# A change to a kernel

A Trainium2 kernel in Tile for eight cores. Each change is traced through the code before it is run; then its result is given, and at the end why.

## The inputs

From the reference program:

~~~python
kernel_name = 'mk_macaron_d1_jaxref_r4_042ac3'
~~~

The reference program's inputs, by name, type and shape, before any split over the cores:

~~~text
L0_attn_x: bfloat16 [8, 1024, 256]
L0_attn_Wq: bfloat16 [256, 256]
L0_attn_bq: bfloat16 [256]
L0_attn_Wk: bfloat16 [256, 64]
L0_attn_bk: bfloat16 [64]
L0_attn_Wv: bfloat16 [256, 64]
L0_attn_bv: bfloat16 [64]
L0_attn_Wc: bfloat16 [64, 64]
L0_attn_We: bfloat16 [64, 64]
L0_attn_Wo: bfloat16 [256, 256]
L0_attn_bo: bfloat16 [256]
L0_attn_gamma: bfloat16 [256]
L0_attn_beta: bfloat16 [256]
L0_ffn_W_r: bfloat16 [256, 256]
L0_ffn_W_k: bfloat16 [256, 256]
L0_ffn_W_v: bfloat16 [256, 256]
L0_ffn_mu_r: bfloat16 [256]
L0_ffn_mu_k: bfloat16 [256]
~~~

## The kernel

This version passes the check below. Parts that the changes do not touch are left out, as marked.

~~~python
import numpy as np
import ml_dtypes
from contextlib import ExitStack
from concourse import bass, mybir
from concourse.libnrt import PhysicalAddress, get_dma_mask_from_physical, logical_to_physical_core_id
AF = mybir.ActivationFunctionType
OP = mybir.AluOpType
BF = mybir.dt.bfloat16
F32 = mybir.dt.float32
SEG1 = [2, 2, 2, 2]
SEG2 = [2, 2, 2, 1, 1]
SEG3 = [1, 1, 2, 1, 1, 1, 1]
VPEN = 0.1
STEPBIAS = 3.0
NEAR = 0.05
SEED, JIT, ROUNDS = 255131, 0.03, 18
LN_EPS = 1e-5
EPS = 1e-6
NEG = -1e30
PEMASK = (0,)
def input_shard_spec():
    return {"L0_attn_x": (("core_a", "core_b", "hbm"), None, None)}
def _consts():
    k = np.arange(128)
    ident = np.eye(128, dtype=np.float32)
    tri = (np.arange(64)[None, :] >= (k % 64)[:, None]).astype(np.float32)
    mneg = np.where(tri > 0, 0.0, NEG)
    blk = np.tile((k[:, None] // 16 == np.arange(8)[None, :]).astype(np.float32), (1, 4))
    par = ((k[:, None] // 16) % 2 == np.arange(2)[None, :]).astype(np.float32)
    return np.concatenate([ident, tri, blk, par, mneg], axis=1).astype(ml_dtypes.bfloat16)
class Bank:
    def __init__(self, shape, dt):
        self.shape, self.dt, self.t, self.left, self.users, self.slot = shape, dt, None, 0, 0, None
class Op:
    def __init__(self, alts, deps, banks, bias):
        self.alts, self.deps, self.banks, self.bias = alts, deps, banks, bias
        self.succ, self.prio, self.end, self.eng, self.ready_at = [], 0.0, None, None, None
def _ranges(seg):
    return [(sum(seg[:i]), n) for i, n in enumerate(seg)]
class Graph:
    LAT = 0.2
    def __init__(self):
        self.ops, self.writers, self.readers = [], {}, {}
        self.avail = {}
        self.bias = 0.0
    def add(self, alts, r=(), w=()):
        deps, banks, t0 = set(), [], 0.0
        for k in r:
            deps.update(self.writers.get(k, ()))
            t0 = max(t0, self.avail.get(k, 0.0))
        for k in w:
            deps.update(self.writers.get(k, ()))
            deps.update(self.readers.get(k, ()))
        op = Op(alts, deps, [], self.bias)
        op.t0 = t0
        deps.discard(op)
        for k in list(r) + list(w):
            b = k[0] if isinstance(k, tuple) else k
            if isinstance(b, Bank) and b not in op.banks:
                op.banks.append(b)
                b.left += 1
                b.users += 1
        for k in r:
            self.readers.setdefault(k, []).append(op)
        for k in w:
            self.writers.setdefault(k, []).append(op)
        for d in deps:
            d.succ.append(op)
        self.ops.append(op)
        return op
    def lag(self, d, e):
        return 0.0 if d == e == "T" else 0.13 if d == e else self.LAT
    def forward(self, rank):
        free, slots, busy = dict(self.free), [0.0] * 8, [None] * 8
        left, slot_of = {}, {}
        npend = [len(op.deps) for op in self.ops]
        end, eng, at = [0.0] * len(self.ops), [None] * len(self.ops), {}
        ready = [op for op in self.ops if not op.deps]
        seq, span = [], 0.0
        while ready:
            cands, lo = [], 1e9
            nfree = [slots[i] for i in range(8) if busy[i] is None]
            nfree.sort()
            for op in ready:
                ts = 0.0
                n = sum(b not in slot_of for b in op.banks)
                if n:
                    if len(nfree) < n:
                        continue
                    ts = nfree[n - 1] + self.LAT
                if op.i not in at:
                    at[op.i] = [max([op.t0] + [end[d.i] + self.lag(eng[d.i], e) for d in op.deps]) for e, _, _ in op.alts]
                best = None
                for a, (e, c, _) in enumerate(op.alts):
                    t = max(free.get(e, 0.0), at[op.i][a], ts)
                    sc = t + c + (VPEN if e == "V" else 0.0)
                    if best is None or sc < best[0] - 1e-9:
                        best = (sc, t, a)
                cands.append((best[1], op, best[2]))
                lo = min(lo, best[1])
            assert cands, "PSUM deadlock"
            t, op, a = max((c for c in cands if c[0] <= lo + NEAR), key=lambda c: rank[c[1].i])
            e, c, _ = op.alts[a]
            ready.remove(op)
            opened = {}
            for b in [b for b in op.banks if b not in slot_of]:
                j = min((j for j in range(8) if busy[j] is None), key=lambda j: slots[j])
                busy[j], slot_of[b], opened[b], left[b] = b, j, j, b.users
            seq.append((op, a, t, opened, t - free.get(e, 0.0)))
            end[op.i], eng[op.i] = t + c, e
            free[e] = t + c
            span = max(span, t + c)
            for b in op.banks:
                left[b] -= 1
                slots[slot_of[b]] = max(slots[slot_of[b]], t + c)
                if not left[b]:
                    busy[slot_of[b]] = None
            for s in op.succ:
                npend[s.i] -= 1
                if not npend[s.i]:
                    ready.append(s)
        assert len(seq) == len(self.ops)
        return span, seq
    def backward(self, seq):
        free, npend, start = {}, [len(op.succ) for op in self.ops], [0.0] * len(self.ops)
        alt, pos = {}, {}
        for op, a, t, _, _ in seq:
            alt[op.i], pos[op.i] = op.alts[a][:2], t
        ready = [op for op in self.ops if not op.succ]
        while ready:
            cands = []
            for op in ready:
                e, c = alt[op.i]
                t = max([free.get(e, 0.0)] + [start[s.i] + self.lag(e, alt[s.i][0]) for s in op.succ])
                cands.append((t, op))
            lo = min(c[0] for c in cands)
            t, op = max((c for c in cands if c[0] <= lo + NEAR), key=lambda c: pos[c[1].i])
            e, c = alt[op.i]
            ready.remove(op)
            start[op.i] = free[e] = t + c
            for d in op.deps:
                npend[d.i] -= 1
                if not npend[d.i]:
                    ready.append(d)
        return start
    def schedule(self, alloc, keep_busy):
        for i, op in enumerate(self.ops):
            op.i = i
        for op in reversed(self.ops):
            op.prio = min(a[1] for a in op.alts) + max([s.prio + self.LAT for s in op.succ], default=0.0)
        rnd = np.random.RandomState(SEED)
        rank = [op.prio + op.bias for op in self.ops]
        best = None
        for it in range(ROUNDS):
            span, seq = self.forward(rank)
            if best is None or span < best[0]:
                best = (span, seq)
            if it % 6 == 5:
                span, seq = best
            rank = [x + JIT * (it % 6) * rnd.uniform(-1, 1) for x in self.backward(seq)]
        span, seq = best
        print("predicted", span)
        for op, a, t, opened, gap in seq:
            e, c, fn = op.alts[a]
            for b, j in opened.items():
                b.slot = j
                b.t = alloc(b)
            if e == "T" and gap > 0.25:
                for b in opened:
                    if b.dt == F32 and b.shape[0] == 128:
                        keep_busy(b, gap - 0.1)
                        break
            fn()
            op.end, op.eng = t + c, e
def cV(cols, k=1, ptr=0):
    return (cols / 0.96 / k + 65 + 60 * ptr) / 1e3
def cA(cols, psum=True, ap=0):
    return (cols / 1.2 + (50 if psum else 93) + 93 * ap) / 1e3
def cG(cols, cyc=2):
    return (cols * cyc / 1.4 + 185) / 1e3
def cT(cols, n=1):
    return n * max(cols * 0.5, 27) / 1e3
def kernel(tc, ins, outs):
    nc = tc.nc
    V, A, G, T = nc.vector, nc.scalar, nc.gpsimd, nc.tensor
    I = {k.replace("L0_attn_", "").replace("L0_", ""): v for k, v in ins.items()}
    out = outs[0]
    cst = nc.inline_tensor(_consts(), name="consts")
    with ExitStack() as es:
        W = es.enter_context(tc.sbuf_pool(name="w", bufs=1))
        PS = es.enter_context(tc.psum_pool(name="ps", bufs=1))
        gr = Graph()
        cnt = [0]
        def sb(shape, dt=BF):
            cnt[0] += 1
            return W.tile(shape, dt, name=f"t{cnt[0]}")
        def ps(shape, dt=F32):
            return Bank(shape, dt)
        def alloc(b):
            return PS.tile(b.shape, b.dt, tag=f"b{b.slot}", bufs=1, name=f"b{b.slot}")
        def keep_busy(b, gap):
            d = " ".join("abcde"[:len(b.shape) - 1])
            o = b.t[:].rearrange(f"p {d} -> p ({d})")
            n = min(256, int(np.prod(b.shape[1:])))
            for _ in range(int(gap * 1e3 / (n * 0.45))):
                T.matmul(o[:, 0:n], ident, ones[:, 0:n], start=True, stop=True, skip_group_check=True)
        neg1 = W.tile([128, 1], F32, name="neg1")
        V.memset(neg1[:], -1.0)
        ones = W.tile([128, 256], BF, name="ones")
        V.memset(ones[:], 1.0)
        warm = W.tile([128, 1], F32, name="warm")
        A.activation(warm[:], neg1[:], AF.Exp)
        xall = W.tile([128, 8, 256], BF, name="xall")
        cs = W.tile([128, 128 + 64 + 32 + 2 + 64], BF, name="cs")
        n0 = 2
        NS = len(SEG3)
        nc.sync.dma_start(out=xall[:, 0:n0], in_=I["x"][0, 0:128 * n0, :].rearrange("(c p) d -> p c d", p=128))
        nc.sync.dma_start(out=cs[:], in_=cst[:, :])
        muv = W.tile([128, 2, 2], BF, name="muv")
        G.dma_start(out=muv[:, 1], in_=I["ffn_mu_k"].rearrange("(j r) -> r j", j=2))
        wn = {}
        def load(n, e):
            t = W.tile([128, 2, 256], BF, name=n)
            e.dma_start(out=t[:], in_=I[n].rearrange("(o p) c -> p o c", p=128))
            wn[n] = t
            return t
# ... lines 227 to 231 left out
        wc = W.tile([64, 64], BF, name="wc")
        we = W.tile([64, 64], BF, name="we")
        nc.sync.dma_start(out=wc[:], in_=I["Wc"][:, :])
        nc.sync.dma_start(out=we[:], in_=I["We"][:, :])
        wkv_n = W.tile([128, 2, 2, 64], BF, name="wkv_n")
        nc.sync.dma_start(out=wkv_n[:, 0], in_=I["Wk"].rearrange("(o p) c -> p o c", p=128))
        nc.sync.dma_start(out=wkv_n[:, 1], in_=I["Wv"].rearrange("(o p) c -> p o c", p=128))
        bkv = W.tile([64, 2], BF, name="bkv")
# ... lines 240 to 242 left out
        rz = W.tile([128, 256], BF, name="rz")
# ... lines 244 to 248 left out
        wo = W.tile([128, 2, 256], BF, name="wo")
        bc = {}
        def load_row(n):
            bc[n] = W.tile([128, 256], BF, name=n)
            nc.sync.dma_start(out=bc[n][:], in_=I[n].rearrange("(o c) -> o c", o=1).to_broadcast([128, 256]))
        load_row("bo")
        for j in range(2):
            nc.sync.dma_start(out=wo[:, j, :], in_=I["Wo"].rearrange("(g j r) c -> j g r c", g=4, j=2)[j])
        load_row("beta")
        load_row("gamma")
        ident = cs[:, 0:128]
        tri = cs[:, 128:192]
        mneg = cs[:, 226:290]
        blk = cs[:, 192:224]
        par = W.tile([128, 2], F32, name="par")
        epsb = W.tile([128, 1], F32, name="epsb")
        V.memset(epsb[:], EPS)
        xT1 = W.tile([128, 2, 1025], BF, name="xT1")
        xT3 = W.tile([128, 2, 1025], BF, name="xT3")
        V.memset(xT1[:, :, 0:1], 0.0)
        V.memset(xT3[:, :, 0:1], 0.0)
        v1 = W.tile([128, 8, 4, 17], BF, name="v1")
        G.memset(v1[:, :, :, 16:17], 1.0)
        v1bd = W.tile([128, 16, 4, 2, 17], BF, name="v1bd")
        bz = W.tile([128, 192], BF, name="bz")
        G.memset(bz[:], 0.0)
        G.memset(bz[64:65, 64:192], 1.0)
        nhalf = W.tile([128, 2], F32, name="nhalf")
        G.memset(nhalf[:], -0.5)
        x1all = W.tile([128, 8, 256], BF, name="x1all")
        x2all = W.tile([128, 8, 256], BF, name="x2all")
        yall = W.tile([128, 8, 256], BF, name="yall")
        kft = W.tile([128, 8, 128], BF, name="kft")
        every = [W.tile([128, 8, 256 * SEG3[i]], BF, name=f"every{i}") for i in range(NS)]
        gr.avail.update({"cs": 3.45, "ffn_W_k": 3.1, "ffn_W_r": 3.85, "mu1": 4.0, "mu0": 4.1, "ffn_W_v": 5.6,
                         **{("x", i): 5.25 if i >= n0 else 2.62 for i in range(8)}, "wc": 5.8, "we": 5.9, "wkv": 6.5,
                         "bkv0": 8.0, "wq": 8.5, "rz0": 9.5, "bo": 10.0, "wo": 11.0, "beta": 11.6, "gamma": 12.2,
                         "late": 8.0})
        gr.free = {"V": 0.4, "A": 2.5, "G": 2.2}
        b9 = ps([128, 512])
        def wake():
            for _ in range(6):
                T.matmul(b9.t[:], ones[:, 0:128], ones[:].unsqueeze(1).to_broadcast([128, 2, 256]), start=True, stop=True)
        gr.add([("T", 3.4, wake)], [], [b9])
        vec = W.tile([128, 2, 2], F32, name="vec")
        omu = W.tile([128, 2, 2], F32, name="omu")
        gr.add([("V", 0.1, lambda: V.tensor_copy(par[:], cs[:, 224:226]))], ["cs"], ["par"])
        for i in (1, 0):
            gr.add([("V", 0.07, lambda i=i: V.tensor_copy(vec[:, i], muv[:, i]))], [f"mu{i}"], [f"vec{i}"])
            gr.add([("V", 0.07, lambda i=i: V.tensor_scalar(omu[:, i], muv[:, i], -1.0, 1.0, OP.mult, OP.add))],
                   [f"mu{i}"], [f"omu{i}"])
        mix = {}
        def prep_w(n, off):
            b = ps([128, 2, 256], BF)
            def tr():
                for ct in range(2):
                    for dt in range(2):
                        T.transpose(b.t[:, ct, dt * 128:(dt + 1) * 128], wn[n][:, dt, ct * 128:(ct + 1) * 128], ident)
# ... lines 307 to 309 left out
                gr.add([("V", cV(512), lambda: V.tensor_scalar_mul(wt[:], b.t[:], 0.25)),
                        ("A", cA(512), lambda: A.mul(wt[:], b.t[:], 0.25))], [b], [n + "T"])
# ... lines 312 to 316 left out
                    gr.add([("V", cV(256, 1, 1), lambda wt=wt, sc=sc, ct=ct: V.tensor_scalar_mul(
                                wt[:, ct], b.t[:, ct], sc[:, off, ct:ct + 1])),
                            ("A", cA(256, True, 1), lambda wt=wt, sc=sc, ct=ct: A.activation(
                                wt[:, ct], b.t[:, ct], AF.Copy, scale=sc[:, off, ct:ct + 1]))],
                           [b, f"vec{off}" if wt is wa else f"omu{off}"], [n + "T"])
# ... lines 322 to 326 left out
        def tr_attn():
            T.transpose(b1.t[:, 0, 0:64], wc[:], ident[0:64, 0:64])
            for kv in range(2):
                for o in range(2):
                    T.transpose(b1.t[:, 1 + 2 * kv + o, :], wkv_n[:, kv, o, :], ident)
        tsb = sb([64, 5, 128])
        gr.add([("T", cT(128, 5), tr_attn)], ["wc", "wkv", "cs"], [b1])
        def cp_attn():
            A.copy(tsb[:, 0, 0:64], b1.t[:, 0, 0:64])
            A.copy(tsb[:, 1:5, :], b1.t[:, 1:5, :])
# ... lines 337 to 341 left out
        gr.add([("V", cV(128), lambda: V.tensor_copy(
            mrep[:], b2.t[:].rearrange("i (g f) -> i g f", g=4).unsqueeze(2).to_broadcast([64, 4, 2, 16])))], [b2], ["mrep"])
        gr.add([("V", cV(64), lambda: V.tensor_copy(mm1[:], b2.t[:]))], [b2], ["mm1"])
# ... lines 345 to 347 left out
        def mm_kv():
            for o in range(2):
                T.matmul(b3.t[:, o, 0:128], tsb[:, 1 + o, :], mrf, start=True, stop=True)
                T.matmul(b3.t[:, o, 128:192], tsb[:, 3 + o, :], mm1[:], start=True, stop=True)
        gr.add([("T", cT(384), mm_kv)], ["tsb", "mrep", "mm1"], [b3])
        gr.add([("V", cV(256), lambda: V.tensor_copy(wkk[:], b3.t[:, :, 0:128]))], [b3], ["wkk"])
        gr.add([("V", cV(128), lambda: V.tensor_copy(wvv[:], b3.t[:, :, 128:192]))], [b3], ["wvv"])
        bvc = sb([64, 2, 128])
        for i in range(2):
            gr.add([("V", cV(128), lambda i=i: V.tensor_copy(bvc[:, i], bkv[:, i:i + 1].to_broadcast([64, 128])))],
                   ["bkv0"], [("bvc", i)])
        b4 = ps([128, 192])
        def mm_b():
            T.matmul(b4.t[:, 0:64], bvc[:, 1], mm1[:], start=True, stop=True)
            T.matmul(b4.t[:, 64:192], bvc[:, 0], mrf, start=True, stop=True)
        gr.add([("T", cT(96, 2), mm_b)], [("bvc", 0), ("bvc", 1), "mm1", "mrep"], [b4])
        bvh = sb([128, 192])
        def cp_b():
            V.tensor_copy(bvh[:], b4.t[:])
            V.tensor_copy(bz[0:1], bvh[0:1])
            V.tensor_tensor(bz[32:33], b4.t[32:33], bvh[32:33], OP.subtract)
# ... lines 369 to 373 left out
            gr.add([("G", cG(256, 1), lambda wqo=wqo, wqi=wqi: G.tensor_copy(wqo, wqi)),
                    ("V", cV(256, 2), lambda wqo=wqo, wqi=wqi: V.tensor_copy(wqo, wqi)),
                    ("A", cA(256, False), lambda wqo=wqo, wqi=wqi: A.copy(wqo, wqi))], ["wq"], ["wqp"])
        woc, cms, cmn, junk = sb([128, 3, 256]), sb([128, 3], F32), sb([128, 3], F32), sb([128, 256])
        wsrc = [(wo[:, 0], "wo"), (wo[:, 1], "wo"), (bc["bo"][:], "bo")]
        for i, (src, key) in enumerate(wsrc):
            gr.add([("A", cA(256, False, 1), lambda i=i, src=src: A.activation(junk[:], src, AF.Copy, accum_out=cms[:, i:i + 1])),
                    ("V", 0.34, lambda i=i, src=src: V.tensor_reduce(cms[:, i:i + 1], src, mybir.AxisListType.X, OP.add))],
                   [key], [(cms.name, i)])
            gr.add([("V", 0.067, lambda i=i: V.tensor_scalar_mul(cmn[:, i:i + 1], cms[:, i:i + 1], -1.0 / 256)),
                    ("G", 0.18, lambda i=i: G.tensor_scalar_mul(cmn[:, i:i + 1], cms[:, i:i + 1], -1.0 / 256))],
                   [(cms.name, i)], [(cmn.name, i)])
            gr.add([("V", cV(256, 4, 1), lambda i=i, src=src: V.tensor_scalar_add(woc[:, i], src, cmn[:, i:i + 1])),
                    ("A", cA(256, False, 1), lambda i=i, src=src: A.activation(woc[:, i], src, AF.Identity, bias=cmn[:, i:i + 1]))],
                   [(cmn.name, i), key], ["woc" if i < 2 else "boc"])
        def stats(src, keys, NC, psum=None):
            st, mv, rs = sb([128, NC, 6], F32), sb([128, NC, 2], F32), sb([128, NC], F32)
            for c in range(NC):
# ... lines 392 to 396 left out
            gr.add([("V", 0.067, lambda: V.tensor_scalar_add(ve[:], mv[:, :, 1], LN_EPS)),
                    ("G", 0.2, lambda: G.tensor_scalar_add(ve[:], mv[:, :, 1], LN_EPS))], vk, [ve.name])
            gr.add([("G", 0.35 + 0.16 * NC, lambda: G.tensor_tensor(rs[:], ve[:], nhalf[:, 0:NC], OP.pow))],
                   [ve.name], [rs.name])
            return mv, rs
        def ln(src, keys, NC):
            mv, rs = stats(src, keys, NC)
            xn = sb([128, NC, 256])
            for c in range(NC):
                gr.add([("V", cV(256, 4, 2), lambda c=c: V.tensor_scalar(
                    xn[:, c], src()[:, c], mv[:, c, 0:1], rs[:, c:c + 1], OP.subtract, OP.mult)),
                        ("G", 0.95, lambda c=c: G.tensor_scalar(
                            xn[:, c], src()[:, c], mv[:, c, 0:1], rs[:, c:c + 1], OP.subtract, OP.mult))],
                    [keys[c], rs.name, (mv.name, c)], [(xn.name, c)])
            return xn
        def to_chan(xn, dst, dkey, NC):
            b = ps([128, 2, 128 * NC], BF)
            def tr(c):
                for o in range(2):
                    T.transpose(b.t[:, o, c * 128:(c + 1) * 128], xn[:, c, o * 128:(o + 1) * 128], ident)
            for c in range(NC):
                gr.add([("T", cT(256), lambda c=c: tr(c))], [(xn.name, c), "cs"], [(b, c)])
            gr.add([("A", cA(256 * NC), lambda: A.copy(dst, b.t[:])),
                    ("V", cV(256 * NC), lambda: V.tensor_copy(dst, b.t[:]))], [(b, c) for c in range(NC)], [dkey])
        def ffn(src, sk, xT, xTk, tile0, NC, prev, dstall, dk):
# ... lines 422 to 424 left out
            def x():
                return src[:, tile0:tile0 + NC]
# ... lines 427 to 433 left out
            def mk():
                wa, wb = mix["ffn_W_k"]
                for dt in range(2):
                    n = 0
                    for o in range(2):
                        for w, sh in ((wa, 1), (wb, 0)):
                            T.matmul(kb.t[:, dt], w[:, o, dt * 128:(dt + 1) * 128], xT[:, o, t0 + sh:t0 + sh + N],
                                     start=n == 0, stop=n == 3)
                            n += 1
            gr.add([("T", cT(1024 * NC), mk)], xk + ["ffn_W_kT"], [kb])
            gr.add([("A", cA(256 * NC), lambda: A.activation(kr[:], kb.t[:], AF.Relu)),
                    ("V", cV(256 * NC), lambda: V.tensor_scalar_max(kr[:], kb.t[:], 0.0))], [kb], [kr.name])
            gr.add([("V", cV(256 * NC, 2), lambda: V.tensor_tensor(k2[:], kr[:], kr[:], OP.mult)),
                    ("A", cA(256 * NC, False), lambda: A.activation(k2[:], kr[:], AF.Square)),
                    ("G", cG(256 * NC), lambda: G.tensor_tensor(k2[:], kr[:], kr[:], OP.mult))], [kr.name], [k2.name])
            def mr():
                wa, wb = mix["ffn_W_r"]
                for c in range(NC):
                    n = 0
                    for o in range(2):
                        for w, sh in ((wa, 1), (wb, 0)):
                            T.matmul(rb.t[:, c], xT[:, o, t0 + c * 128 + sh:t0 + c * 128 + sh + 128], w[:, o],
                                     start=n == 0, stop=n == 3)
                            n += 1
            gr.add([("T", cT(1024 * NC), mr)], xk + ["ffn_W_rT"], [rb])
            gr.add([("A", cA(256 * NC), lambda: A.activation(th[:], rb.t[:], AF.Tanh, scale=0.5))], [rb], [th.name])
            def mvv():
                for c in range(NC):
                    for dt in range(2):
                        T.matmul(vb.t[:, c], k2[:, dt, c * 128:(c + 1) * 128], mix["ffn_W_v"][:, dt],
                                 start=dt == 0, stop=dt == 1)
            gr.add([("T", cT(512 * NC), mvv)], [k2.name, "ffn_W_vT"], [vb])
            gr.add([("V", cV(256 * NC), lambda: V.scalar_tensor_tensor(u[:], th[:], 1.0, vb.t[:], OP.add, OP.mult))],
                   [th.name, vb], [u.name])
            gr.add([("V", cV(256 * NC, 2), lambda: V.tensor_tensor(dst, u[:], x(), OP.add)),
                    ("G", cG(256 * NC), lambda: G.tensor_tensor(dst, u[:], x(), OP.add))], [u.name] + xkey, dkey)
        def attn(s, tile0, NC):
# ... lines 471 to 475 left out
            gr.add([("G", cG(256 * NC), lambda: G.tensor_tensor(x1b[:], x1, bb, OP.add)),
                    ("V", cV(256 * NC, 2), lambda: V.tensor_tensor(x1b[:], x1, bb, OP.add))], xk + ["beta"], [x1b.name])
            xn = ln(lambda: x1, xk, NC)
            NB = 2 * NC
            xnb = sb([128, NC, 256])
            ob = woc[:, 2].unsqueeze(1).to_broadcast([128, NC, 256])
            gr.add([("G", cG(256 * NC), lambda: G.tensor_tensor(xnb[:], xn[:], ob, OP.add)),
                    ("V", cV(256 * NC, 2), lambda: V.tensor_tensor(xnb[:], xn[:], ob, OP.add))],
                   [(xn.name, c) for c in range(NC)] + ["boc"], [xnb.name])
# ... lines 485 to 487 left out
            def mk():
                for o in range(2):
                    T.matmul(kb.t[:], wkk[:, o], xT[:, o], start=o == 0, stop=False)
                T.matmul(kb.t[:], bz[:, 64:192], ones[:, 0:N], start=False, stop=True)
# ... lines 492 to 495 left out
            gr.add([("V", cV(N), lambda: V.scalar_tensor_tensor(kf[:], ke[:], 1.0, kb.t[:], OP.min, OP.max))],
                   [kb, ke.name], [kf.name])
            for p in range(2):
                gr.add([("V", cV(N, 4, 1), lambda p=p: V.tensor_scalar_mul(kfm[:, :, p], kfb, par[:, p:p + 1])),
                        ("A", cA(N, False, 1), lambda p=p: A.activation(kfm[:, :, p], kfb, AF.Copy, scale=par[:, p:p + 1]))],
                       [kf.name, "par"], [kfm.name])
            tbk = ps([128, NC, 128], BF)
            def trk():
                for c in range(NC):
                    T.transpose(tbk.t[:, c], kf[:, c * 128:(c + 1) * 128], ident)
            gr.add([("T", cT(N), trk)], [kf.name], [tbk])
            gr.add([("A", cA(N), lambda: A.copy(kft[:, tile0:tile0 + NC, :], tbk.t[:])),
                    ("V", cV(N), lambda: V.tensor_copy(kft[:, tile0:tile0 + NC, :], tbk.t[:]))], [tbk], [("kft", s)])
            vz = v1bd[:, 2 * tile0:2 * tile0 + NB]
            def vinit():
                for p in range(2):
                    G.memset(vz[64 * p:64 * p + 64, :, :, 1 - p, :], 0.0)
            gr.add([("G", 0.1 + 0.2 * NC, vinit)], ["late"], [("v1bd", s, "z")])
            vb = ps([128, NC, 64])
            def mv_():
                T.matmul(vb.t[:], ones[:, 0:128], bz[:, 0:64].unsqueeze(1).to_broadcast([128, NC, 64]),
                         start=True, stop=False, skip_group_check=True)
                for c in range(NC):
                    for o in range(2):
                        T.matmul(vb.t[:, c], xT[:, o, c * 128:(c + 1) * 128], wvv[:, o], start=False, stop=o == 1,
                                 skip_group_check=True)
            gr.add([("T", cT(64, 5 * NC) + 0.1, mv_)], [xT.name, "wvv", "bkv"], [vb])
            def ev(dst, src, cols):
                return [("A", cA(cols), lambda: A.copy(dst(), src())), ("V", cV(cols), lambda: V.tensor_copy(dst(), src()))]
            gr.add(ev(lambda: v1[:, tile0:tile0 + NC, :, 0:16], lambda: vb.t[:, 0:NC].rearrange("p c (g d) -> p c g d", g=4), 64 * NC),
                   [vb], [("v1", s)])
            for h in range(2):
                hp = slice(64 * h, 64 * h + 64)
                def same(e, h=h, hp=hp):
                    return lambda: e(v1bd[hp, 2 * tile0 + h:2 * tile0 + NB:2, :, h], v1[hp, tile0:tile0 + NC])
                gr.add([("G", cG(68 * NC, 1), same(G.tensor_copy)), ("V", cV(68 * NC, 2), same(V.tensor_copy)),
# ... lines 532 to 538 left out
            def mq():
                for j in range(2):
                    for o in range(2):
                        T.matmul(qb.t[:, :, j], wq[:, o, j], xT[:, o].rearrange("p (b q) -> p b q", q=64),
                                 start=o == 0 and j == 0, stop=False, skip_group_check=True)
                    T.matmul(qb.t[:, :, j], rz[:, j * 128:(j + 1) * 128], ones[:, 0:N].rearrange("p (b q) -> p b q", q=64), start=False, stop=True,
                             skip_group_check=True)
            gr.add([("T", cT(6 * N), mq)], [xT.name, "wqp", "rz0"], [qb])
            qe, qf = sb([128, NB, 2, 64]), sb([128, NB, 2, 64])
            gr.add([("A", cA(256 * NC, True, 1), lambda: A.activation(qe[:], qb.t[:], AF.Exp, bias=neg1[:]))], [qb], [qe.name])
            gr.add([("V", cV(256 * NC), lambda: V.scalar_tensor_tensor(qf[:], qe[:], 1.0, qb.t[:], OP.min, OP.max))],
                   [qb, qe.name], [qf.name])
            sT = sb([128, 4, NB, 2, 64])
            if NC:
                gs = (0, 1, 2, 3)
                sp = {g: ps([128, NB, 2, 64]) for g in gs}
                def sc(gs=gs, sp=sp):
                    for g in gs:
                        if g in PEMASK:
                            T.matmul(sp[g].t[:].rearrange("k b j q -> k (b j) q"), ident,
                                     mneg.unsqueeze(1).to_broadcast([128, 2 * NB, 64]), start=True, stop=False, skip_group_check=True)
                    for b in range(NB):
                        for g in gs:
                            r = slice(32 * g, 32 * g + 32)
                            T.matmul(sp[g].t[:, b], kfm[r, b].rearrange("r p k -> r (p k)"), qf[r, b], start=b == 0 and g not in PEMASK, stop=True,
                                     tile_position=(32 * g, 0), skip_group_check=True)
                gr.add([("T", 0.22 + 0.066 * NB + cT(256 * NC, len(PEMASK)), sc)], [kfm.name, qf.name, "cs"], [sp[g] for g in gs])
                for g in gs:
                    def tb_():
                        return tri.unsqueeze(1).to_broadcast([128, 2 * NB, 64])
                    def sv(g):
                        return sT[:, g].rearrange("k b j q -> k (b j) q")
                    if g in PEMASK:
                        gr.add([("A", cA(256 * NC), lambda g=g, sp=sp: A.activation(sT[:, g], sp[g].t[:], AF.Relu)),
                                ("V", cV(256 * NC), lambda g=g, sp=sp: V.tensor_scalar_max(sT[:, g], sp[g].t[:], 0.0))],
                               [sp[g]], [(sT.name, g)])
                        continue
                    gr.add([("A", cA(256 * NC), lambda g=g, sp=sp: A.copy(sT[:, g], sp[g].t[:])),
                            ("V", cV(256 * NC), lambda g=g, sp=sp: V.tensor_copy(sT[:, g], sp[g].t[:]))], [sp[g]], [(sT.name, g, 0)])
                    gr.add([("G", cG(256 * NC), lambda g=g: G.tensor_tensor(sv(g), sv(g), tb_(), OP.mult)),
                            ("V", cV(256 * NC, 2), lambda g=g: V.tensor_tensor(sv(g), sv(g), tb_(), OP.mult))],
                           [(sT.name, g, 0), "cs"], [(sT.name, g)])
            Sb_ = ps([128, 2 * NC, 68])
            def st():
                first = True
                def vv(t, n):
                    return v1[:, t].rearrange("p g d -> p (g d)").unsqueeze(1).to_broadcast([128, n, 68])
                for t in range(tile0):
                    T.matmul(Sb_.t[:], kft[:, t], vv(t, 2 * NC), start=first, stop=False, skip_group_check=True)
                    first = False
                for c in range(1, NC):
                    t = tile0 + c - 1
                    T.matmul(Sb_.t[:, 2 * c:], kft[:, t], vv(t, 2 * (NC - c)), start=first, stop=True, skip_group_check=True)
                    first = False
                for c in range(NC):
                    t = tile0 + c
                    T.matmul(Sb_.t[:, 2 * c + 1].rearrange("p (g d) -> p g d", g=4), kft[:, t], v1bd[:, 2 * t, :, 0, :],
                             start=first, stop=True, skip_group_check=True)
                    first = False
            gr.add([("T", cT(136 * NC, tile0 + 1), st)],
                   [("kft", i) for i in range(s + 1)] + [("v1", i) for i in range(s + 1)] + [("v1s", s), ("v1bd", s, "z")], [Sb_])
            Sb = sb([128, 2 * NC, 4, 2, 17])
            lo = 0 if s else 1
            nb = 8 * NC - 4 * lo
            def sev():
                V.tensor_tensor(Sb[:, lo:].rearrange("p s g b d -> p (s g) b d"),
                                Sb_.t[:, lo:].rearrange("p s (g d) -> p (s g) d", g=4).unsqueeze(2).to_broadcast([128, nb, 2, 17]),
                                blk[:, 0:2 * nb].rearrange("p (g b) -> p g b", b=2).unsqueeze(3).to_broadcast([128, nb, 2, 17]),
                                OP.mult)
            gr.add([("V", cV(272 * NC), sev)], [Sb_, "cs"], [Sb.name])
            yb = ps([128, NC, 256])
            for c in range(NC):
                ti = tile0 + c
                nm = ps([128, 2, 8, 17])
                def num(c=c, ti=ti, nm=nm):
                    first = True
                    for h in range(2):
                        if ti or h:
                            T.matmul(nm.t[:, h].rearrange("q h d -> q (h d)"), qf[:, 2 * c + h].rearrange("p j q -> p (j q)"),
                                     Sb[:, 2 * c + h].rearrange("p a b d -> p (a b d)"), start=first, stop=False, skip_group_check=True)
                            first = False
                    for h in range(2):
                        for g in range(4):
                            T.matmul(nm.t[:, h, 2 * g:2 * g + 2].rearrange("q p d -> q (p d)"),
                                     sT[:, g, 2 * c + h].rearrange("k j q -> k (j q)"),
                                     v1bd[:, 2 * ti + h, g].rearrange("k p d -> k (p d)"), start=False, stop=True, skip_group_check=True)
                gr.add([("T", cT(136, 2) + cT(60, 8), num)],
                       [qf.name, Sb.name, ("v1bd", s), ("v1s", s), ("v1bd", s, "z")] + [(sT.name, g) for g in range(4)], [nm])
                dn, rc, o_ = sb([128, 2, 8], F32), sb([128, 2, 8], F32), sb([128, 2, 8, 16])
                gr.add([("V", 0.082, lambda nm=nm, dn=dn: V.tensor_scalar_add(dn[:], nm.t[:, :, :, 16], EPS)),
                        ("A", 0.17, lambda nm=nm, dn=dn: A.activation(dn[:], nm.t[:, :, :, 16], AF.Identity, bias=epsb[:]))], [nm], [dn.name])
                gr.add([("V", 0.17, lambda dn=dn, rc=rc: V.reciprocal(rc[:], dn[:]))], [dn.name], [rc.name])
                def mo2(nm=nm, rc=rc, o_=o_):
                    V.tensor_tensor(o_[:], nm.t[:, :, :, 0:16], rc[:].unsqueeze(3).to_broadcast([128, 2, 8, 16]), OP.mult)
                gr.add([("V", cV(256), mo2)], [nm, rc.name], [o_.name])
                tb = ps([128, 2, 128], BF)
                def tro(o_=o_, tb=tb):
                    for h in range(2):
                        T.transpose(tb.t[:, h], o_[:, h].rearrange("q a d -> q (a d)"), ident)
# ... lines 638 to 640 left out
                        ("V", cV(256), lambda tb=tb, oT=oT: V.tensor_copy(oT[:].rearrange("p j h q -> p h j q"), tb.t[:].rearrange("p h (j q) -> p h j q", j=2)))], [tb], [oT.name])
                def my(c=c, oT=oT):
                    for j in range(2):
                        T.matmul(yb.t[:, c], oT[:, j].rearrange("p h q -> p (h q)"), woc[:, j], start=j == 0, stop=False)
                    T.matmul(yb.t[:, c], ident, xnb[:, c], start=False, stop=True)
# ... lines 646 to 649 left out
            for c in range(NC):
                gr.add([("A", cA(256) + 0.1, lambda c=c: A.activation(sq[:, c], yb.t[:, c], AF.Square, accum_out=ss[:, c:c + 1]))],
                       [(yb, c)], [(ss.name, c)])
            sk = [(ss.name, c) for c in range(NC)]
            gr.add([("V", 0.067, lambda: V.tensor_scalar(ve[:], ss[:], 1.0 / 256, LN_EPS, OP.mult, OP.add)),
                    ("G", 0.2, lambda: G.tensor_scalar(ve[:], ss[:], 1.0 / 256, LN_EPS, OP.mult, OP.add))], sk, [ve.name])
            gr.add([("G", 0.35 + 0.16 * NC, lambda: G.tensor_tensor(rs[:], ve[:], nhalf[:, 0:NC], OP.pow))],
                   [ve.name], [rs.name])
            for c in range(NC):
                gr.add([("A", cA(256, True, 1), lambda c=c: A.activation(z[:, c], yb.t[:, c], AF.Copy, scale=rs[:, c:c + 1])),
                        ("V", cV(256, 1, 1), lambda c=c: V.tensor_scalar_mul(z[:, c], yb.t[:, c], rs[:, c:c + 1]))],
                       [(yb, i) for i in range(NC)] + [rs.name], [z.name])
            gb = bc["gamma"][:].unsqueeze(1).to_broadcast([128, NC, 256])
            gr.add([("V", cV(256 * NC, 2), lambda: V.tensor_tensor(zg[:], z[:], gb, OP.mult)),
                    ("G", cG(256 * NC), lambda: G.tensor_tensor(zg[:], z[:], gb, OP.mult))], [z.name, "gamma"], [zg.name])
            gr.add([("V", cV(256 * NC, 2), lambda: V.tensor_tensor(x2, zg[:], x1b[:], OP.add)),
                    ("G", cG(256 * NC), lambda: G.tensor_tensor(x2, zg[:], x1b[:], OP.add))], [zg.name, x1b.name], [("x2", tile0 + c) for c in range(NC)])
        outr = out.rearrange("r (c p) d -> p r c d", p=128)
        with tc.collective(replica_groups=[list(range(8))], shared_outs=[e[:] for e in every], sems=NS) as cc:
            prev = None
            for t, n in _ranges(SEG1):
                gr.bias = STEPBIAS * (8 - t - n) / 2
# ... lines 672 to 698 left out
                gr.add([("G", 0.2, send)], [("y", tile0 + c) for c in range(NC)], [("sent", s)])
# ... lines 700 to 704 left out
~~~

## The check

Each version is built for the chip and then run in the instruction-level simulator with its race detector on. The run must end, and the outputs must be finite and agree with the reference within bounds. A version can fail by a data race, a semaphore race, a deadlock, NaN or inf, wrong values, a read of memory that it has not written, or a refusal by the build. The simulator fills memory that was never written with NaN and refuses most reads of bytes that still belong to an earlier tile. Tile gives a tile its slot at its first write; tiles of one tag take their slots in the order in which the code first writes them, while other ready work may be reordered; a deadlock over slots is found when the kernel is built.

## Change 1, to the kernel above

~~~diff
--- before.py
+++ after.py
@@ -11,13 +11,14 @@
 SEG2 = [2, 2, 2, 1, 1]
 SEG3 = [1, 1, 2, 1, 1, 1, 1]
 VPEN = 0.1
+FUSE = 0.3
 STEPBIAS = 3.0
 NEAR = 0.05
 SEED, JIT, ROUNDS = 255131, 0.03, 18
 LN_EPS = 1e-5
 EPS = 1e-6
 NEG = -1e30
-PEMASK = (0,)
+PEMASK = (0, 1)
 def input_shard_spec():
     return {"L0_attn_x": (("core_a", "core_b", "hbm"), None, None)}
 def _consts():
@@ -34,7 +35,7 @@
 class Op:
     def __init__(self, alts, deps, banks, bias):
         self.alts, self.deps, self.banks, self.bias = alts, deps, banks, bias
-        self.succ, self.prio, self.end, self.eng, self.ready_at = [], 0.0, None, None, None
+        self.succ, self.prio, self.end, self.eng, self.absorbs = [], 0.0, None, None, {}
 def _ranges(seg):
     return [(sum(seg[:i]), n) for i, n in enumerate(seg)]
 class Graph:
@@ -69,9 +70,9 @@
         self.ops.append(op)
         return op
     def lag(self, d, e):
-        return 0.0 if d == e == "T" else 0.13 if d == e else self.LAT
+        return 0.0 if e is None else 0.0 if d == e == "T" else 0.13 if d == e else self.LAT
     def forward(self, rank):
-        free, slots, busy = dict(self.free), [0.0] * 8, [None] * 8
+        free, slots, busy, gone = dict(self.free), [0.0] * 8, [None] * 8, {}
         left, slot_of = {}, {}
         npend = [len(op.deps) for op in self.ops]
         end, eng, at = [0.0] * len(self.ops), [None] * len(self.ops), {}
@@ -88,27 +89,38 @@
                     if len(nfree) < n:
                         continue
                     ts = nfree[n - 1] + self.LAT
+                if op.i in gone:
+                    cands.append((end[gone[op.i].i], op, -1))
+                    lo = min(lo, cands[-1][0])
+                    continue
                 if op.i not in at:
                     at[op.i] = [max([op.t0] + [end[d.i] + self.lag(eng[d.i], e) for d in op.deps]) for e, _, _ in op.alts]
                 best = None
                 for a, (e, c, _) in enumerate(op.alts):
                     t = max(free.get(e, 0.0), at[op.i][a], ts)
-                    sc = t + c + (VPEN if e == "V" else 0.0)
+                    sc = t + c + (VPEN if e == "V" else 0.0) - (FUSE if a in op.absorbs else 0.0)
                     if best is None or sc < best[0] - 1e-9:
                         best = (sc, t, a)
                 cands.append((best[1], op, best[2]))
                 lo = min(lo, best[1])
             assert cands, "PSUM deadlock"
             t, op, a = max((c for c in cands if c[0] <= lo + NEAR), key=lambda c: rank[c[1].i])
-            e, c, _ = op.alts[a]
             ready.remove(op)
+            e, c = op.alts[a][:2]
+            if a < 0:
+                e, c = None, 0.0
+            elif a in op.absorbs:
+                gone[op.absorbs[a].i] = op
             opened = {}
             for b in [b for b in op.banks if b not in slot_of]:
                 j = min((j for j in range(8) if busy[j] is None), key=lambda j: slots[j])
                 busy[j], slot_of[b], opened[b], left[b] = b, j, j, b.users
             seq.append((op, a, t, opened, t - free.get(e, 0.0)))
-            end[op.i], eng[op.i] = t + c, e
-            free[e] = t + c
+            if a < 0:
+                end[op.i], eng[op.i] = end[gone[op.i].i], eng[gone[op.i].i]
+            else:
+                end[op.i], eng[op.i] = t + c, e
+                free[e] = t + c
             span = max(span, t + c)
             for b in op.banks:
                 left[b] -= 1
@@ -125,13 +137,13 @@
         free, npend, start = {}, [len(op.succ) for op in self.ops], [0.0] * len(self.ops)
         alt, pos = {}, {}
         for op, a, t, _, _ in seq:
-            alt[op.i], pos[op.i] = op.alts[a][:2], t
+            alt[op.i], pos[op.i] = op.alts[a][:2] if a >= 0 else (None, 0.0), t
         ready = [op for op in self.ops if not op.succ]
         while ready:
             cands = []
             for op in ready:
                 e, c = alt[op.i]
-                t = max([free.get(e, 0.0)] + [start[s.i] + self.lag(e, alt[s.i][0]) for s in op.succ])
+                t = max([free.get(e, 0.0) if e else 0.0] + [start[s.i] + self.lag(e, alt[s.i][0]) for s in op.succ])
                 cands.append((t, op))
             lo = min(c[0] for c in cands)
             t, op = max((c for c in cands if c[0] <= lo + NEAR), key=lambda c: pos[c[1].i])
@@ -161,7 +173,7 @@
         span, seq = best
         print("predicted", span)
         for op, a, t, opened, gap in seq:
-            e, c, fn = op.alts[a]
+            e, c, fn = op.alts[a] if a >= 0 else (None, 0.0, lambda: None)
             for b, j in opened.items():
                 b.slot = j
                 b.t = alloc(b)
@@ -259,7 +271,7 @@
         ident = cs[:, 0:128]
         tri = cs[:, 128:192]
         mneg = cs[:, 226:290]
-        blk = cs[:, 192:224]
+        par16 = cs[:, 224:226]
         par = W.tile([128, 2], F32, name="par")
         epsb = W.tile([128, 1], F32, name="epsb")
         V.memset(epsb[:], EPS)
@@ -293,6 +305,12 @@
         vec = W.tile([128, 2, 2], F32, name="vec")
         omu = W.tile([128, 2, 2], F32, name="omu")
         gr.add([("V", 0.1, lambda: V.tensor_copy(par[:], cs[:, 224:226]))], ["cs"], ["par"])
+        ident2 = sb([128, 2, 64])
+        def mk_i2():
+            for h in range(2):
+                hp = slice(64 * h, 64 * h + 64)
+                G.tensor_copy(ident2[hp], ident[hp, hp].unsqueeze(1).to_broadcast([64, 2, 64]))
+        gr.add([("G", 2 * cG(128, 1), mk_i2)], ["cs", "late"], ["ident2"])
         for i in (1, 0):
             gr.add([("V", 0.07, lambda i=i: V.tensor_copy(vec[:, i], muv[:, i]))], [f"mu{i}"], [f"vec{i}"])
             gr.add([("V", 0.07, lambda i=i: V.tensor_scalar(omu[:, i], muv[:, i], -1.0, 1.0, OP.mult, OP.add))],
@@ -442,7 +460,8 @@
                             n += 1
             gr.add([("T", cT(1024 * NC), mk)], xk + ["ffn_W_kT"], [kb])
             gr.add([("A", cA(256 * NC), lambda: A.activation(kr[:], kb.t[:], AF.Relu)),
-                    ("V", cV(256 * NC), lambda: V.tensor_scalar_max(kr[:], kb.t[:], 0.0))], [kb], [kr.name])
+                           ("V", cV(256 * NC), lambda: V.tensor_scalar_max(kr[:], kb.t[:], 0.0))],
+                          [kb], [kr.name])
             gr.add([("V", cV(256 * NC, 2), lambda: V.tensor_tensor(k2[:], kr[:], kr[:], OP.mult)),
                     ("A", cA(256 * NC, False), lambda: A.activation(k2[:], kr[:], AF.Square)),
                     ("G", cG(256 * NC), lambda: G.tensor_tensor(k2[:], kr[:], kr[:], OP.mult))], [kr.name], [k2.name])
@@ -553,16 +572,17 @@
                 gs = (0, 1, 2, 3)
                 sp = {g: ps([128, NB, 2, 64]) for g in gs}
                 def sc(gs=gs, sp=sp):
-                    for g in gs:
-                        if g in PEMASK:
-                            T.matmul(sp[g].t[:].rearrange("k b j q -> k (b j) q"), ident,
-                                     mneg.unsqueeze(1).to_broadcast([128, 2 * NB, 64]), start=True, stop=False, skip_group_check=True)
+                    for i, g in enumerate(PEMASK):
+                        h = slice(64 * (i % 2), 64 * (i % 2) + 64)
+                        T.matmul(sp[g].t[:].rearrange("k b j q -> k (b j) q"), ident2[h].rearrange("k p m -> k (p m)"),
+                                 mneg[h].unsqueeze(1).to_broadcast([64, 2 * NB, 64]), start=True, stop=False,
+                                 tile_position=(64 * (i % 2), 0), skip_group_check=True)
                     for b in range(NB):
                         for g in gs:
                             r = slice(32 * g, 32 * g + 32)
                             T.matmul(sp[g].t[:, b], kfm[r, b].rearrange("r p k -> r (p k)"), qf[r, b], start=b == 0 and g not in PEMASK, stop=True,
                                      tile_position=(32 * g, 0), skip_group_check=True)
-                gr.add([("T", 0.22 + 0.066 * NB + cT(256 * NC, len(PEMASK)), sc)], [kfm.name, qf.name, "cs"], [sp[g] for g in gs])
+                gr.add([("T", 0.22 + 0.066 * NB + cT(256 * NC, (len(PEMASK) + 1) // 2), sc)], [kfm.name, qf.name, "cs", "ident2"], [sp[g] for g in gs])
                 for g in gs:
                     def tb_():
                         return tri.unsqueeze(1).to_broadcast([128, 2 * NB, 64])
@@ -578,34 +598,35 @@
                     gr.add([("G", cG(256 * NC), lambda g=g: G.tensor_tensor(sv(g), sv(g), tb_(), OP.mult)),
                             ("V", cV(256 * NC, 2), lambda g=g: V.tensor_tensor(sv(g), sv(g), tb_(), OP.mult))],
                            [(sT.name, g, 0), "cs"], [(sT.name, g)])
-            Sb_ = ps([128, 2 * NC, 68])
+            Sb_ = ps([128, 2 * NC, 17])
             def st():
                 first = True
+                def acc(o, t, r, stop):
+                    for g in range(4):
+                        T.matmul(o[32 * g:32 * g + 32], kft[:, t, 32 * g:32 * g + 32], r(g), start=first, stop=stop,
+                                 tile_position=(0, 32 * g), skip_group_check=True)
                 def vv(t, n):
-                    return v1[:, t].rearrange("p g d -> p (g d)").unsqueeze(1).to_broadcast([128, n, 68])
+                    return lambda g: v1[:, t, g].unsqueeze(1).to_broadcast([128, n, 17])
                 for t in range(tile0):
-                    T.matmul(Sb_.t[:], kft[:, t], vv(t, 2 * NC), start=first, stop=False, skip_group_check=True)
+                    acc(Sb_.t[:], t, vv(t, 2 * NC), False)
                     first = False
                 for c in range(1, NC):
                     t = tile0 + c - 1
-                    T.matmul(Sb_.t[:, 2 * c:], kft[:, t], vv(t, 2 * (NC - c)), start=first, stop=True, skip_group_check=True)
+                    acc(Sb_.t[:, 2 * c:], t, vv(t, 2 * (NC - c)), True)
                     first = False
                 for c in range(NC):
                     t = tile0 + c
-                    T.matmul(Sb_.t[:, 2 * c + 1].rearrange("p (g d) -> p g d", g=4), kft[:, t], v1bd[:, 2 * t, :, 0, :],
-                             start=first, stop=True, skip_group_check=True)
+                    acc(Sb_.t[:, 2 * c + 1], t, lambda g: v1bd[:, 2 * t, g, 0, :], True)
                     first = False
-            gr.add([("T", cT(136 * NC, tile0 + 1), st)],
+            gr.add([("T", cT(34 * NC, 4 * tile0) + cT(17, 8 * NC - 4), st)],
                    [("kft", i) for i in range(s + 1)] + [("v1", i) for i in range(s + 1)] + [("v1s", s), ("v1bd", s, "z")], [Sb_])
-            Sb = sb([128, 2 * NC, 4, 2, 17])
+            Sb = sb([128, 2 * NC, 2, 17])
             lo = 0 if s else 1
-            nb = 8 * NC - 4 * lo
+            nb = 2 * NC - lo
             def sev():
-                V.tensor_tensor(Sb[:, lo:].rearrange("p s g b d -> p (s g) b d"),
-                                Sb_.t[:, lo:].rearrange("p s (g d) -> p (s g) d", g=4).unsqueeze(2).to_broadcast([128, nb, 2, 17]),
-                                blk[:, 0:2 * nb].rearrange("p (g b) -> p g b", b=2).unsqueeze(3).to_broadcast([128, nb, 2, 17]),
-                                OP.mult)
-            gr.add([("V", cV(272 * NC), sev)], [Sb_, "cs"], [Sb.name])
+                V.tensor_tensor(Sb[:, lo:], Sb_.t[:, lo:].unsqueeze(2).to_broadcast([128, nb, 2, 17]),
+                                par16.unsqueeze(1).unsqueeze(3).to_broadcast([128, nb, 2, 17]), OP.mult)
+            gr.add([("V", cV(68 * NC), sev)], [Sb_, "cs"], [Sb.name])
             yb = ps([128, NC, 256])
             for c in range(NC):
                 ti = tile0 + c
@@ -614,15 +635,18 @@
                     first = True
                     for h in range(2):
                         if ti or h:
-                            T.matmul(nm.t[:, h].rearrange("q h d -> q (h d)"), qf[:, 2 * c + h].rearrange("p j q -> p (j q)"),
-                                     Sb[:, 2 * c + h].rearrange("p a b d -> p (a b d)"), start=first, stop=False, skip_group_check=True)
-                            first = False
+                            for g in range(4):
+                                r = slice(32 * g, 32 * g + 32)
+                                T.matmul(nm.t[:, h, 2 * g:2 * g + 2].rearrange("q p d -> q (p d)"), qf[r, 2 * c + h].rearrange("p j q -> p (j q)"),
+                                         Sb[r, 2 * c + h].rearrange("p b d -> p (b d)"), start=first, stop=False,
+                                         tile_position=(32 * g, 0), skip_group_check=True)
+                                first = False
                     for h in range(2):
                         for g in range(4):
                             T.matmul(nm.t[:, h, 2 * g:2 * g + 2].rearrange("q p d -> q (p d)"),
                                      sT[:, g, 2 * c + h].rearrange("k j q -> k (j q)"),
                                      v1bd[:, 2 * ti + h, g].rearrange("k p d -> k (p d)"), start=False, stop=True, skip_group_check=True)
-                gr.add([("T", cT(136, 2) + cT(60, 8), num)],
+                gr.add([("T", cT(34, 8) + cT(60, 8), num)],
                        [qf.name, Sb.name, ("v1bd", s), ("v1s", s), ("v1bd", s, "z")] + [(sT.name, g) for g in range(4)], [nm])
                 dn, rc, o_ = sb([128, 2, 8], F32), sb([128, 2, 8], F32), sb([128, 2, 8, 16])
                 gr.add([("V", 0.082, lambda nm=nm, dn=dn: V.tensor_scalar_add(dn[:], nm.t[:, :, :, 16], EPS)),
@@ -655,13 +679,16 @@
                     ("G", 0.2, lambda: G.tensor_scalar(ve[:], ss[:], 1.0 / 256, LN_EPS, OP.mult, OP.add))], sk, [ve.name])
             gr.add([("G", 0.35 + 0.16 * NC, lambda: G.tensor_tensor(rs[:], ve[:], nhalf[:, 0:NC], OP.pow))],
                    [ve.name], [rs.name])
+            gb = bc["gamma"][:]
             for c in range(NC):
-                gr.add([("A", cA(256, True, 1), lambda c=c: A.activation(z[:, c], yb.t[:, c], AF.Copy, scale=rs[:, c:c + 1])),
-                        ("V", cV(256, 1, 1), lambda c=c: V.tensor_scalar_mul(z[:, c], yb.t[:, c], rs[:, c:c + 1]))],
-                       [(yb, i) for i in range(NC)] + [rs.name], [z.name])
-            gb = bc["gamma"][:].unsqueeze(1).to_broadcast([128, NC, 256])
-            gr.add([("V", cV(256 * NC, 2), lambda: V.tensor_tensor(zg[:], z[:], gb, OP.mult)),
-                    ("G", cG(256 * NC), lambda: G.tensor_tensor(zg[:], z[:], gb, OP.mult))], [z.name, "gamma"], [zg.name])
+                zop = gr.add([("A", cA(256, True, 1), lambda c=c: A.activation(z[:, c], yb.t[:, c], AF.Copy, scale=rs[:, c:c + 1])),
+                              ("V", cV(256, 1, 1), lambda c=c: V.tensor_scalar_mul(z[:, c], yb.t[:, c], rs[:, c:c + 1])),
+                              ("V", cV(256, 1, 1), lambda c=c: V.scalar_tensor_tensor(
+                                  zg[:, c], yb.t[:, c], rs[:, c:c + 1], gb, OP.mult, OP.mult))],
+                             [(yb, i) for i in range(NC)] + [rs.name, "gamma"], [(z.name, c)])
+                zop.absorbs[2] = gr.add([("V", cV(256, 2), lambda c=c: V.tensor_tensor(zg[:, c], z[:, c], gb, OP.mult)),
+                                         ("G", cG(256), lambda c=c: G.tensor_tensor(zg[:, c], z[:, c], gb, OP.mult))],
+                                        [(z.name, c), "gamma"], [zg.name])
             gr.add([("V", cV(256 * NC, 2), lambda: V.tensor_tensor(x2, zg[:], x1b[:], OP.add)),
                     ("G", cG(256 * NC), lambda: G.tensor_tensor(x2, zg[:], x1b[:], OP.add))], [zg.name, x1b.name], [("x2", tile0 + c) for c in range(NC)])
         outr = out.rearrange("r (c p) d -> p r c d", p=128)
~~~

### Trace

1. Inventory in diff order.
- Constants: `FUSE = 0.3`; `PEMASK` becomes `(0, 1)`.
- `Op`: `absorbs = {}` replaces `ready_at`.
- `lag`, `forward`, `backward`, `schedule`: alternative -1 stands for an absorbed op with engine None.
- `blk` goes; `par16 = cs[:, 224:226]` comes in.
- `ident2`, a [128, 2, 64] bf16 SBUF tile, is filled by GpSimd under key "ident2".
- ffn `kr`: layout of the text only.
- `sc`: mask matmuls with K=64 for groups 0 and 1, banks `sp[0]` and `sp[1]`.
- `st`: `Sb_` shrinks to [128, 2*NC, 17], with four column-tiled matmuls per step.
- `sev`: `Sb` becomes [128, 2*NC, 2, 17].
- `num`: four K=32 row-tiled matmuls per h into the one bank `nm`.
- z/zg: work per tile c, with a fused alternative.

2. Scheduler. Can an absorbed op be lost or run early? The zg op reads `(z.name, c)`, so it becomes ready after zop. If zop takes alternative 2, `gone[op.absorbs[a].i] = op`, and the zg op becomes candidate -1 at zop's end. In `forward`, `e, c = None, 0.0`, and its end and engine are copied from zop, so successors see a real engine. In `backward`, `free.get(e, 0.0) if e else 0.0` guards the None entry, and `lag` with None as consumer returns 0. In `schedule`, the function is a lambda that does nothing. Every op still enters `seq`, so `assert len(seq) == len(self.ops)` holds. The zg op has no banks, so `n` is 0 and the PSUM test cannot skip it. No deadlock comes from here.

3. Fused z. It writes `zg[:, c]` though its key names only `(z.name, c)`. Could x2 be emitted first? x2 reads `zg.name`, whose writers are both zg ops, each a successor of its zop, so emission is zop, zg, x2, and Tile orders the real accesses. With NC=2, c=0 fused and c=1 plain, `zg[:, 0]` and `zg[:, 1]` each get one write. Operands are `yb.t` in PSUM, `rs` as [128,1], and `gb` in SBUF: one PSUM tensor input, as the Trainium skill's PSUM page requires of VectorE. The allocations of `z` and `zg` are in left-out lines, but the old code already used `z[:, c]` and `zg[:]` against `[128, NC, 256]`.

4. `ident2`. Rows 0-63 receive `ident[0:64, 0:64]` twice and rows 64-127 `ident[64:128, 64:128]` twice, so both halves are written. The score op lists "ident2" as a read. For i=0 the product is sum over r of ident2[r, k] * mneg[r, n] = mneg[k%64, n]; for i=1 rows 64-127 of `mneg` hold the same pattern, because `tri` uses `k % 64`. The values match the old full identity. Relu turns about -1e30 into 0, so no inf appears. SBUF growth is 256 bytes per partition, while `Sb` shrinks.

5. Score banks. With NC=2, NB=4: mask 0 covers rows 0-63 and 512 columns of `sp[0]`; mask 1 covers rows 64-127 and 512 columns of `sp[1]`. These are different banks. Then at b=0 the g=0 score (rows 0-31) writes `sp[0]`, and the g=1 score (rows 32-63) writes `sp[1]`. The second pair deserves a question: mask 1 and the g=1 score use disjoint rows of the array and share a bank. What separates them in time? The g=1 score must wait for mask 0, which holds rows 0-63, and mask 0 was issued before mask 1 with the same length. The start gap is a few ns, so mask 1's tail may still be writing. Nothing in the code orders the two beyond the queue. This is a possible conflict, left open until step 8.

6. `st`. Output `o[32*g:32*g + 32]`, weights `kft[:, t, 32g:32g+32]`, `tile_position=(0, 32 * g)`: four column tiles in four quadrants of one bank. The PSUM page of the Trainium skill says different column tiles may access one bank on disjoint partitions. Flags: `first` stays True over all four g of the first `acc`, and each start clears only its own quadrant. First trip s=0, NC=2: c=1 writes slots 2-3 from t=0 with start; then slot 1 is written onto clear bits (overwrite), and slot 3 adds. Slot 0 is unwritten, and `lo = 1` skips it. At NC=1, tile0=6 (a later segment), six tiles accumulate in both slots, then slot 1 adds its half block. Each closure over `t` is called at once, so late binding does no harm.

7. `sev`. `Sb_.t[:, lo:]` broadcasts to [128, nb, 2, 17], nb = 3 or 4 for NC=2. `par16` columns 224-225 lie after ident 128, tri 64, blk 32, so they hold parity (k//16)%2. Partition p in group g=p//32 is head 2g+b, so the masked block equals the diagonal entries that the old `blk` kept. Shapes [128,1,2,1] broadcast properly. `num` skips `Sb[:, 0]` when `ti or h` is false. Values close.

8. `num`. For h=0, ti=1 the issue order is:
- g=0: rows 0-31, output `nm.t[:, 0, 0:2]`, 34 fp32 columns, start=True.
- g=1: rows 32-63, output `nm.t[:, 0, 2:4]`.
- g=2: rows 64-95; g=3: rows 96-127; then h=1 likewise.

All outputs cover partitions 0-127, and `nm` is 2*8*17*4 = 1088 bytes, one bank. The flags work out: only the first matmul has start, clearing the bank, and the rest overwrite disjoint columns. Timing is the question: does anything make g=1 wait for g=0? Their row groups differ, and the tensor-engine page of the Trainium skill shows such matmuls starting about 4 ns apart and running concurrently. Its PSUM page says different row tiles cannot access one bank at the same time, that software must synchronise them, and that two such writes raise the collision error at 4 or more columns. Here there are 34. Tile gives two TensorE instructions queue order only, which does not suffice across row tiles. There is no wait, no separate PSUM tile per g, and no intervening full-array matmul between g=0 and g=3. The old code used one K=128 matmul per h, which held all rows.

9. After those eight, the `sT` matmuls are full K=128 and overlap every row group, so they follow the row tiles properly. The scores for g=0,2,3 each keep one row tile per bank, apart from the masks; mask 0 overlaps the g=0 rows. The z/zg consumers and `mo2` see complete banks through Tile's dependencies. The left-out parts of ffn, prep_w, stats and send are not judged; `blk` has no printed use left.

10. Weighing. Arithmetic, shapes, flags and the absorbed-op bookkeeping all hold. The first suspected fault in emission order is step 5's mask 1 against the g=1 score, which depends on timing. The firmer one is step 8's four row tiles writing `nm` together, which occurs in every attention tile. Both are suspected as unordered TensorE writes into one PSUM bank. The expected result is a conflict on `nm` (or `sp[1]`) rather than wrong arithmetic. The doubt is whether the detector treats queue order on one engine as sufficient; in that case the version would pass.

Verdict before the run: it fails with a data race (chance of passing: 39 in 100).

### Result

The version failed with a data race.

~~~text
concourse.bass_interp.WorkerRaceCondition: Worker process crashed during simulation: 1 (exit code 1), 2 (exit code 1), 3 (exit code 1), 4 (exit code 1), 5 (exit code 1), 6 (exit code 1), 7 (exit code 1), 8 (exit code 1)
Worker 1 raised bass_rust.PsumBankConflict: PSUM bank conflict (core 0): PE WRITE(b5_871) and the earlier PE WRITE(b5_871) both use PSUM bank 5, partitions 0-31, and nothing orders them: the earlier instruction is PE instruction #446 and engine PE is only synchronized with PE instructions through #396. PSUM collision: two Tensor Engine matmuls from different row tiles (stationary operands at SBUF partitions 0 and 32, tiling mode 32x128) write the same PSUM bank quadrant (partitions 0-127 and 0-127) without ordering. The PE array runs different row tiles of one tiling mode concurrently; on trn2 [cut]
Prior Instruction I-872 :  PE Matmult wait:S[Activation_88]>=41 out=[dt.float32@b5_871_set+136:[[272, 128], [1, 34]]] in=[dt.bfloat16@t69_245_set+34:[[136, 32], [1, 34]], dt.bfloat16@t67_243_set+128:[[512, 32], [1, 128]]] start_tensor_calc=True stop_tensor_calc=False tile_size=(32, 128) tile_position=(0, 0) ldweights=False  layer=timed_kernel
Current Instruction I-873 :  PE Matmult out=[dt.float32@b5_871_set+170:[[272, 128], [1, 34]]] in=[dt.bfloat16@t69_245_set+4386:[[136, 32], [1, 34]], dt.bfloat16@t67_243_set+16512:[[512, 32], [1, 128]]] start_tensor_calc=False stop_tensor_calc=False tile_size=(32, 128) tile_position=(32, 0) ldweights=False  layer=timed_kernel
Prior Instruction Traceback:
File "kernel.py", line 730, in kernel
gr.schedule(alloc, keep_busy)
File "kernel.py", line 185, in schedule
fn()
File "kernel.py", line 640, in num
T.matmul(nm.t[:, h, 2 * g:2 * g + 2].rearrange("q p d -> q (p d)"), qf[r, 2 * c + h].rearrange("p j q -> p (j q)"),
E
~~~

## Trying a fix

Step 8 found it: I-872 (`tile_position` (0, 0), #446) and I-873 ((32, 0)) are g=0 and g=1 at h=1, offsets 136 and 170 of `b5_871`. Separate banks would cost four per tile; `blk` padding of `Sb` permits one K=128 matmul per h.

~~~diff
--- before.py
+++ after.py
@@ -272,5 +272,5 @@
         tri = cs[:, 128:192]
         mneg = cs[:, 226:290]
-        par16 = cs[:, 224:226]
+        blk = cs[:, 192:200]
         par = W.tile([128, 2], F32, name="par")
         epsb = W.tile([128, 1], F32, name="epsb")
@@ -621,11 +621,12 @@
             gr.add([("T", cT(34 * NC, 4 * tile0) + cT(17, 8 * NC - 4), st)],
                    [("kft", i) for i in range(s + 1)] + [("v1", i) for i in range(s + 1)] + [("v1s", s), ("v1bd", s, "z")], [Sb_])
-            Sb = sb([128, 2 * NC, 2, 17])
+            Sb = sb([128, 2 * NC, 4, 2, 17])
             lo = 0 if s else 1
             nb = 2 * NC - lo
             def sev():
-                V.tensor_tensor(Sb[:, lo:], Sb_.t[:, lo:].unsqueeze(2).to_broadcast([128, nb, 2, 17]),
-                                par16.unsqueeze(1).unsqueeze(3).to_broadcast([128, nb, 2, 17]), OP.mult)
-            gr.add([("V", cV(68 * NC), sev)], [Sb_, "cs"], [Sb.name])
+                V.tensor_tensor(Sb[:, lo:].rearrange("p s g b d -> p s (g b) d"),
+                                Sb_.t[:, lo:].unsqueeze(2).to_broadcast([128, nb, 8, 17]),
+                                blk.unsqueeze(1).unsqueeze(3).to_broadcast([128, nb, 8, 17]), OP.mult)
+            gr.add([("V", cV(272 * NC), sev)], [Sb_, "cs"], [Sb.name])
             yb = ps([128, NC, 256])
             for c in range(NC):
@@ -636,10 +637,7 @@
                     for h in range(2):
                         if ti or h:
-                            for g in range(4):
-                                r = slice(32 * g, 32 * g + 32)
-                                T.matmul(nm.t[:, h, 2 * g:2 * g + 2].rearrange("q p d -> q (p d)"), qf[r, 2 * c + h].rearrange("p j q -> p (j q)"),
-                                         Sb[r, 2 * c + h].rearrange("p b d -> p (b d)"), start=first, stop=False,
-                                         tile_position=(32 * g, 0), skip_group_check=True)
-                                first = False
+                            T.matmul(nm.t[:, h].rearrange("q h d -> q (h d)"), qf[:, 2 * c + h].rearrange("p j q -> p (j q)"),
+                                     Sb[:, 2 * c + h].rearrange("p a b d -> p (a b d)"), start=first, stop=False, skip_group_check=True)
+                            first = False
                     for h in range(2):
                         for g in range(4):
@@ -647,5 +645,5 @@
                                      sT[:, g, 2 * c + h].rearrange("k j q -> k (j q)"),
                                      v1bd[:, 2 * ti + h, g].rearrange("k p d -> k (p d)"), start=False, stop=True, skip_group_check=True)
-                gr.add([("T", cT(34, 8) + cT(60, 8), num)],
+                gr.add([("T", cT(136, 2) + cT(60, 8), num)],
                        [qf.name, Sb.name, ("v1bd", s), ("v1s", s), ("v1bd", s, "z")] + [(sT.name, g) for g in range(4)], [nm])
                 dn, rc, o_ = sb([128, 2, 8], F32), sb([128, 2, 8], F32), sb([128, 2, 8, 16])
~~~

All writers of `nm` now hold all 128 rows, so no two row tiles meet there. `blk` puts each row's 17 sums in its own head's slot of 136 columns and zeros elsewhere; `Sb_` stays at 17 columns with its column tiles. `Sb` regains its old size, beside 256 new bytes of `ident2`. The masks and first scores ran before the stop without a report; the fused z, the later segments and bf16 accuracy are a modest risk. Chance of passing: 87 in 100.

The patched version passed the check.

The pass confirms that one K=128 matmul per h over the padded `Sb` cures the conflict on `nm` and keeps the values within bounds; it was not run on a chip. The patch gives up the row-tiled state product and the narrow `Sb`, and keeps the 17-column `Sb_` with its column tiles, `ident2` and the fused z. No run tested those parts alone. The four scores already have a bank per g, so they do not need this mend. Mask 1 and the g=1 score still share `sp[1]` from disjoint rows.

## Why change 1 failed

Change 1 made `num` write the one bank `nm` from four row tiles, at rows `32 * g`, with only queue order between them. The rule comes from the message and from the PSUM page that step 8 cites: different row tiles of one tiling mode may not write one bank and quadrant together. Queue order does not separate them, and disjoint columns do not help. Before the change the `blk` mask kept each head's block apart inside one full-height matmul per h. By that page a chip raises the collision error at four or more fp32 columns; here there are 34.

The trace in hindsight. The verdict, a data race, was right, and step 8 decided it. The message settles step 10's doubt whether queue order suffices for the detector; it does not. Step 8's "For h=0, ti=1" is a valid case, though the reported one is h=1. Step 10's "occurs in every attention tile" holds: `if ti or h` skips h=0 of `ti` 0, but h=1 still does it there.

Step 5's doubt about mask 1 against the g=1 score in `sp[1]` rested on timing. The message speaks of row tiles of one tiling mode, while a 64-row mask and a 32-row score are of two, so it does not confirm that pair. The patched version leaves those lines alone and passes, which settles nothing for a chip.

To carry over. When a full-height matmul is split into row tiles by `tile_position=(32 * g, 0)`, check that no two row tiles of that tiling mode write the same PSUM bank and quadrant with nothing but queue order between them, even at disjoint columns.
